# A change to a kernel

A Trainium2 kernel in raw Bass. Each change is traced through the code before it is run; then its result is given, and at the end why.

## The inputs

The reference program's inputs, by name, type and shape:

~~~text
L0_attn_x: float32 [4, 1024, 256]
L0_attn_W_DQ: float32 [256, 64]
L0_attn_W_UQ: float32 [64, 256]
L0_attn_W_QR: float32 [64, 128]
L0_attn_W_DKV: float32 [256, 64]
L0_attn_W_UK: float32 [64, 256]
L0_attn_W_UV: float32 [64, 256]
L0_attn_W_KR: float32 [256, 8]
L0_attn_W_O: float32 [256, 256]
L0_ffn_Wg: float32 [256, 8]
L0_ffn_W1: float32 [8, 256, 512]
L0_ffn_b1: float32 [8, 512]
L0_ffn_W2: float32 [8, 512, 256]
L0_ffn_b2: float32 [8, 256]
~~~

## The kernel

This version passes the check below. Parts that the changes do not touch are left out, as marked.

~~~python
from contextlib import ExitStack
import concourse.bass as bass
import numpy as np
from concourse import mybir
ALU = mybir.AluOpType
ACT = mybir.ActivationFunctionType
AX = mybir.AxisListType
F32 = mybir.dt.float32
I32 = mybir.dt.int32
U32 = mybir.dt.uint32
P = 128
B, S, D = 4, 1024, 256
HEADS, DH, DR, LAT = 16, 16, 8, 64
QUAD = 32
GROUPS = HEADS // 4
TILES = S // P
CHUNK = 512
CHUNKS = S // CHUNK
DT = D // P
QUARTER = S // 4
WEIGHT_LOADS = 8 + 2
E, TOPK, HID = 8, 2, 512
FT = HID // P
# ... lines 24 to 28 left out
TOKENS = B * S
REGION = TOKENS + P
SPARE = E * REGION
# ... lines 32 to 56 stand in the diff
         for kt in range(4 * c + 4) for hp in range(2)]
NU = len(UNITS)
PER_G = NU // GROUPS
C0 = 8
LAG = 6
S_SLOTS, P_SLOTS = 3, LAG + 2
def offset_in_chunk(c, kt):
    return max(0, kt - 4 * c) * P
def is_diag(u):
    _, c, kt, _ = UNITS[u]
# ... lines 67 to 106 left out
SCORES_AT, PROJ_RING_AT, HOLDER = score_ring()
# ... lines 108 to 110 left out
JOBS = {"proj": 8, "ot": 8, "at": 4, "wo": 4, "x1t": 4, "lg": 4, "rk": 1, "x_t": 4, "c_t": 2,
# ... lines 112 to 134 left out
    first, at = {}, 0
    for kind, n in sequence:
        first[kind, n] = at
# ... lines 138 to 150 left out
        self.n, self.reg, self.start, self.per, self.at = 0, None, 0, 0, 0
# ... lines 152 to 157 left out
        self.reg, self.start, self.per, self.at = reg, start, per, self.n
# ... lines 159 to 161 left out
def layer(nc, x, w_dq, w_uq, w_qr, w_dkv, w_uk, w_uv, w_kr, w_o, wg, w1, b1, w2, b2,
          c_ident, c_sel, c_rope, c_rope_q, c_tri, c_iota, out):
    ctx = ExitStack()
    with ctx:
        def sem(name):
            return ctx.enter_context(nc.semaphore(name))
        psum_scope = ExitStack()
        def psum(name, shape, where=None):
# ... lines 170 to 173 left out
        def sb(name, shape, dt=F32, where=None):
            return (where or keep).enter_context(nc.sbuf_tensor(name, shape, dt))
        ident = sb("ident", [P, P])
# ... lines 177 to 179 left out
        table = sb("table", [P, 2, MOE_TILES], I32)
        tile_expert = sb("tile_expert", [P, MOE_TILES])
        tail_row = sb("tail_row", [P, E], I32)
# ... lines 183 to 189 stand in the diff
        row_gate = sb("row_gate", [P, MOE_TILES])
        dest = sb("dest", [P, Y_SLOTS, 1], U32)
        dummy = sb("padding_rows", [P, Y_SLOTS, 1])
# ... lines 193 to 196 left out
        shift = sb("shift", [P, PIECES, PIECE, 1])
# ... lines 198 to 203 left out
        s_z0 = [sem(f"first_rows_loaded{m}") for m in range(4)]
        s_z = sem("z_loaded")
        s_scat = sem("x1_scattered")
        s_zero = sem("weights_zeroed")
        s_pool0 = sem("constants_set")
        s_setup = sem("weights_padded")
        s_qk = sem("scores_ready")
# ... lines 211 to 213 left out
        s_pv = sem("pv_done")
        s_acc = sem("acc_evacuated")
        ready = {k: sem(f"{k}_in_psum") for k in JOBS}
        taken = {k: sem(f"{k}_taken") for k in JOBS}
# ... lines 218 to 225 left out
        s_w = sem("expert_weights_loaded")
        tails_ready, tables_ready = sem("tail_rows_ready"), sem("tile_tables_ready")
# ... lines 228 to 235 stand in the diff
        s_y_ps, s_y = sem("expert_out_in_psum"), sem("expert_out_ready")
        s_gate = sem("expert_out_weighed")
        s_yst = [sem(f"expert_out_stored{i}") for i in range(Y_SLOTS)]
        s_dest = sem("destinations_ready")
        c_dest = sem("destination_chain")
        s_in = [sem(f"piece_loaded{i}") for i in range(PIECES)]
        s_sum = sem("piece_summed")
# ... lines 243 to 245 left out
        s_shift = sem("final_shift_ready")
        s_o = sem("out_ready")
        s_ost = sem("out_stored")
        c_fp = sem("final_pool_chain")
# ... lines 250 to 299 stand in the diff
        NT, NTHR = MOE_TILES, TOKENS // P
        EXPERT, READ = range(2)
# ... lines 302 to 308 left out
        stats = sb("stats", [P, TILES, 6], where=A)
        mv = sb("mv", [P, TILES, 2], where=A)
        rstd = sb("rstd", [P, TILES, 1], where=A)
# ... lines 312 to 315 left out
        topf = sb("topf", [P, TILES, E], where=A)
# ... lines 317 to 337 left out
        def banks_for_proj(b, n, sequence):
            if sequence is None:
                slot = PROJ_RING_AT[b, n] % S_SLOTS
# ... lines 341 to 343 left out
        x_tiles = x.rearrange("b (n t p) d -> (b n) p t d", t=2, p=P)
        x_batch = x.rearrange("b (t p) d -> b p t d", p=P)
# ... lines 346 to 348 left out
        w1_experts = w1.rearrange("e (t p) n -> e p t n", p=P)
        ps_x, ps_h, ps_y = ([scores[:, k, i, :] for i in range(2)] for k in range(3))
        with nc.Block() as block:
# ... lines 352 to 358 stand in the diff
                    sp.dma_start(x_in[:, m % 2], x_tiles[b * 4 + m]).then_inc(s_xin[m % 2], 16)
                def body(b, nxt):
                    if b >= 2:
# ... lines 362 to 368 stand in the diff
                    if nxt:
# ... lines 370 to 372 left out
                sp.dma_start(wup[0:LAT, :, :, 0:DH].rearrange("p g j d -> p (g j) d"),
                             w_uq.rearrange("k (h d) -> k h d", d=DH)).then_inc(s_up, 16)
# ... lines 375 to 387 left out
                    sp.dma_start(w2_sb[:, e], w2[e].rearrange("(t p) n -> p t n", p=P)).then_inc(s_w, 16)
# ... lines 389 to 409 stand in the diff
                        sp.wait_ge(s_xsT_ps, n - R_SLOTS + 1)
# ... lines 411 to 425 stand in the diff
                        sp.nop(nofuse=True)
                    sp.dma_start(total[:, i], pieces_in[0][i]).then_inc(s_in[i], 16)
                    sp.dma_start(others[i % RING], pieces_in[1][i]).then_inc(s_in[i], 16)
                def piece_out(i):
                    sp.wait_ge(s_o, PIECE * (i + 1))
                    sp.nop(nofuse=True)
                    sp.dma_start(out_pieces[i], total[:, i]).then_inc(s_ost, 16)
                def all_stored(tiles):
# ... lines 434 to 456 stand in the diff
                all_stored(MOE_TILES)
                for i in range(OLD_PIECES, PIECES):
# ... lines 459 to 461 left out
                sp.wait_ge(s_ost, PIECES * 16)
                sp.wait_ge(s_w, 16 * WEIGHT_LOADS)
            @block.tensor
            def _(pe):
# ... lines 466 to 478 left out
                def job(kind, n, b, sequence=None):
# ... lines 480 to 483 left out
                    elif kind == "proj":
                        first = banks_before(sequence)[kind, n]
# ... lines 486 to 495 left out
                    else:
                        key = -1 if sequence is None else banks_before(sequence)[kind, n] % (2 * S_SLOTS)
                        if key in last:
# ... lines 499 to 505 stand in the diff
                            pe.wait_ge(s_xin[n % 2], (b * 2 + n // 2 - 1) * 16)
                        for dt in range(DT):
# ... lines 508 to 550 left out
                    elif kind == "wo":
                        pe.wait_ge(taken["at"], b * 4 + n + 1)
                        for t in range(2):
                            for dt in range(DT):
                                mm = nc.tensor.matmul(misc[:, t * D:(t + 1) * D],
                                                      attn_t[:, n % 2, dt, t * P:(t + 1) * P], wo[:, dt, :],
                                                      start=dt == 0, stop=dt == DT - 1)
                    elif kind == "x1t":
                        pe.wait_ge(s_x1, b * 8 + 2 * n + 2)
# ... lines 560 to 566 stand in the diff
                        pe.wait_ge(taken["x1t"], b * 4 + n + 2)
                        for m in range(2):
                            for dt in range(DT):
                                to = QUAD * (2 * m + dt)
# ... lines 571 to 592 left out
                def qk(b, u):
                    g, c, kt, _ = UNITS[u]
                    o = offset_in_chunk(c, kt)
                    if u % PER_G in (0, C0):
                        pe.wait_ge(taken["proj"], (b * GROUPS + g) * 4 + 2 * c + 2)
                    slots_free(SCORES_AT[b, u], 2)
# ... lines 599 to 606 stand in the diff
                    g, c, kt, hp = UNITS[u]
                    o = offset_in_chunk(c, kt)
                    if g == 0:
                        pe.wait_ge(taken["v"], b * 4 + kt // 2 + 1)
# ... lines 611 to 614 left out
                    else:
# ... lines 616 to 622 stand in the diff
                def body(b, late, nxt):
                    for u in range(0, NU, 2):
# ... lines 625 to 661 left out
                def rows_t(n, first=False):
                    slot, held = n % 2, n % R_SLOTS
# ... lines 664 to 666 left out
                    for dt in range(DT):
                        mm = nc.tensor.transpose(ps_x[slot][:, dt * P:(dt + 1) * P],
                                                 xs[held][:, dt * P:(dt + 1) * P], ident[:])
                    mm.then_inc(s_xsT_ps, 1)
# ... lines 671 to 684 stand in the diff
                    slot = n % 2
                    e = pe.value_load(table[0:1, EXPERT, bass.ds(n, 1)], min_val=0, max_val=E - 1)
# ... lines 687 to 715 left out
            def _(act):
# ... lines 717 to 724 left out
                def evac(kind, n, b, sequence=None):
# ... lines 726 to 728 left out
                    if kind == "x_t":
                        if not (isinstance(b, int) and b == 0):
                            act.wait_ge(ready["kr"], b * 3)
                        to = x_t[:, :, n * 2 * P:(n + 1) * 2 * P]
                    elif kind == "c_t":
                        if not (isinstance(b, int) and b == 0):
                            act.wait_ge(ready["proj"], b * 8)
                            act.wait_ge(ready["v"], b * 4)
                        nc.scalar.copy(latent[:, n * CHUNK:(n + 1) * CHUNK], misc).then_inc(taken[kind], 1)
                        return
# ... lines 739 to 747 stand in the diff
                            act.wait_ge(ready["wo"], b * 4 + n - 1)
                        else:
                            act.wait_ge(ready["ot"], b * 8 + 7)
                        to = attn_t[:, n % 2, :, :]
                    elif kind == "x1t":
                        if n >= 2:
                            act.wait_ge(ready["lg"], b * 4 + 1)
                        to = attn_t[:, n % 2, :, :]
                    nc.scalar.copy(to, m2).then_inc(taken[kind], 1)
                def acc_out(b, n):
                    units = PER_G * (n // 2) + (C0 if n % 2 == 0 else PER_G)
                    act.wait_ge(s_pv, (b * NU + units) // 2)
                    if b * 8 + n >= 2:
                        act.wait_ge(ready["ot"], b * 8 + n - 1)
                    nc.scalar.copy(o_t[:, n % 2, :], acc[:]).then_inc(s_acc, 1)
                def router_exp(b, h=None):
# ... lines 764 to 780 stand in the diff
                            acc_out(b, 2 * (u // PER_G))
                        if u % PER_G == LAG - 1:
                            if u >= PER_G:
# ... lines 784 to 789 left out
                        if b == 0 and u - 1 in FIRST_V:
# ... lines 791 to 798 stand in the diff
                                evac(kind, n, b - 1)
                            if kind in NEXT and nxt:
                                evac(kind, n, b + 1)
                act.dma_start(ident[:], c_ident).then_inc(s_first, 16)
                act.dma_start(wdown[:, :, 0:LAT], w_dq.rearrange("(t p) n -> p t n", p=P)).then_inc(s_first, 16)
                act.dma_start(wdown[:, :, LAT:P], w_dkv.rearrange("(t p) n -> p t n", p=P)).then_inc(s_first, 16)
# ... lines 805 to 814 left out
                def rows_out(n, slot, first=False):
                    act.wait_ge(s_xsT_ps, n + 1)
                    if not first:
                        act.wait_ge(s_h_ps, n - 1)
                    nc.scalar.copy(xs_t[:, slot].rearrange("p t n -> p (t n)"), ps_x[slot][:, 0:D]).then_inc(s_xsT, 1)
                def relu_out(n, slot, first=False):
                    act.wait_ge(s_h_ps, n + 1)
                    if not first:
# ... lines 823 to 841 stand in the diff
                for kind, n in TAIL:
# ... lines 843 to 858 left out
            def _(dve):
                main, late_t = Tally(), Tally()
                def evac(kind, n, b, sequence=None):
# ... lines 862 to 865 left out
                    if kind == "kr" and n == 0:
                        nc.vector.tensor_tensor(kr_part[:], misc[:, 0:QUARTER], rope_q[:], ALU.mult
                                                ).then_inc(taken[kind], 1)
                    elif kind == "kr":
                        nc.vector.tensor_copy(kr[:, (n - 1) * CHUNK:n * CHUNK], misc).then_inc(taken[kind], 1)
                    elif kind == "proj":
                        g, c = n // 2, n % 2
                        q_bank, k_bank = banks_for_proj(b, n, sequence)
# ... lines 874 to 883 stand in the diff
                        m4 = misc.rearrange("p (i j r) -> p i j r", i=4, j=4)
                        if not (isinstance(b, int) and b == 0):
                            dve.wait_ge(ready["at"], (b - 1) * 4 + 2 * c + 2)
                        nc.vector.reciprocal(recip[:], m4[:, :, :, DH]).then_inc(c_main, 1)
# ... lines 888 to 891 left out
                        ).then_inc(taken[kind], 1)
                    elif kind == "wo":
                        if b == 0:
# ... lines 895 to 905 stand in the diff
                        for t in range(2 * n, 2 * n + 2):
                            nc.vector.bn_aggr(mv[:, t, :], stats[:, t, :]).then_inc(s_stat, 1)
                    elif kind == "lg" and n % 2 == 0:
                        nc.vector.tensor_copy(lg_t[:], misc[:, 0:2 * P]).then_inc(taken[kind], 1)
                    elif kind == "lg":
                        by = misc[:, 0:2 * P].rearrange("p (t m a q) -> p t m a q", t=2, m=2, a=DT)
                        to = lg[:, 2 * n - 2:2 * n + 2, :].rearrange("p (m t) e -> p t m e", m=2)
# ... lines 913 to 920 left out
                def step(ins):
                    ins.then_inc(c_late, 1)
                    dve.wait_ge(c_late, late_t.next())
# ... lines 924 to 964 left out
                def positions(b, h=None):
                    ts, tiles = span(h), tiles_of(h)
# ... lines 967 to 972 left out
                def send_off(b, h=None):
                    ts = span(h)
                    step(nc.vector.tensor_scalar(token[:, ts], token[:, ts], float(S), None, ALU.add))
# ... lines 976 to 985 stand in the diff
                        step(nc.vector.tensor_copy(load[:, 0, :], load[:, TILES, :]))
# ... lines 987 to 993 stand in the diff
                    o = offset_in_chunk(c, kt)
# ... lines 995 to 1011 stand in the diff
                            ahead, n = PROJ_JOBS[u - 1]
                            if b + ahead < B:
                                evac("proj", n, b + ahead)
# ... lines 1015 to 1036 left out
                        if late and u == POS_AT + 3:
                            send_off(b - 1)
# ... lines 1039 to 1046 stand in the diff
                plan_steps = Tally()
                def plan_step(ins):
# ... lines 1049 to 1164 left out
                def expert_out(n):
                    dve.wait_ge(s_y_ps, n + 1)
                    e = dve.value_load(table[0:1, EXPERT, bass.ds(n, 1)], min_val=0, max_val=E - 1)
                    nc.vector.tensor_tensor(y_raw[:, n % 2, :], ps_y[n % 2][:, 0:D], b2_sb[:, e, :], ALU.add).then_inc(s_y, 1)
                    dve.wait_ge(c_dest, 3 * n + 3)
                    dve.nop(nofuse=True)
                    dve.wait_ge(s_y, n + 1)
# ... lines 1172 to 1181 stand in the diff
                        nc.vector.bn_stats(fst[:, i, t, :], total[:, i, t, :]).then_inc(s_bn, 1)
                    dve.wait_ge(s_bn, (i + 1) * PIECE)
                    dve.nop(nofuse=True)
                    for t in range(PIECE):
                        nc.vector.bn_aggr(fmv[:, i, t, :], fst[:, i, t, :]).then_inc(s_st, 1)
                def shift_of(k, lo, hi):
                    dve.wait_ge(s_rs, k + 1)
                    dve.nop(nofuse=True)
                    nc.vector.scalar_tensor_tensor(shift[:, lo:hi], fmv[:, lo:hi, :, 0:1], -1.0, frs[:, lo:hi],
                                                   ALU.mult, ALU.mult).then_inc(s_shift, 1)
# ... lines 1192 to 1203 stand in the diff
                dve.wait_ge(s_w, 16 * WEIGHT_LOADS)
                for slot in range(Y_SLOTS):
                    nc.vector.tensor_scalar(dummy[:, slot], lane, float(slot * P), None, ALU.add).then_inc(c_main, 1)
                    v = main.next()
                dve.wait_ge(c_main, v)
                for kind, n in TAIL:
# ... lines 1210 to 1224 left out
                        plan_stage(n, True)
                    elif kind == "tile":
# ... lines 1227 to 1237 stand in the diff
                def mask(b, u):
                    _, c, kt, _ = UNITS[u]
                    o = offset_in_chunk(c, kt)
                    pool.wait_ge(s_clip, b * NU + u + 1)
# ... lines 1242 to 1245 left out
                def rstd_of(b, h=None):
                    ts = span(h)
# ... lines 1248 to 1252 left out
                def scatter(b, n, h=None):
                    k, t = n % 2, n // 2
                    if t == tiles_of(h)[0] and k == 0:
                        pool.wait_ge(s_posr, part(b, h))
                        pool.wait_ge(s_x1, part(b, h, TILES))
# ... lines 1258 to 1264 stand in the diff
                            rstd_of(b - 1)
                        if late and u in SCATTER_AT:
                            scatter(b - 1, SCATTER_AT.index(u))
                        if is_diag(u):
                            mask(b, u)
# ... lines 1270 to 1279 stand in the diff
                    slot = n % Y_SLOTS
# ... lines 1281 to 1294 left out
                def turn(n):
                    send_rows(n - 1)
# ... lines 1297 to 1306 stand in the diff
                nc.gpsimd.memset(fexpo[:], -0.5).then_inc(c_fp, 1)
                chained.next()
                for kind, n in TAIL:
                    if kind == "norm":
                        rstd_of(B - 1, n)
                    elif kind == "tile" and n >= 1:
# ... lines 1313 to 1319 stand in the diff
def constants():
    ident = np.eye(P, dtype=np.float32)
    sel = np.zeros((P, 4, P), np.float32)
    for d in range(DR):
        for j in range(4):
            for half in range(2):
                for q in range(4):
                    to = QUAD * j + DH + DR * half + d
# ... lines 1328 to 1331 left out
    rope = np.ones((P, S), np.float32)
# ... lines 1333 to 1336 left out
    rope_q = np.concatenate([rope[0:QUAD, j * QUARTER:(j + 1) * QUARTER] for j in range(4)])
# ... lines 1338 to 1345 left out
def kernel(**inputs):
# ... lines 1347 to 1351 left out
    for name, a in given.items():
        arrays[f"in_{name}_dram"] = a
        args.append(nc.dram_tensor(f"in_{name}_dram", a.shape, mybir.dt.from_np(a.dtype), kind="ExternalInput").ap())
# ... lines 1355 to 1358 left out
~~~

## The check

Each version is built for the chip and then run in the instruction-level simulator with its race detector on. The run must end, and the outputs must be finite and agree with the reference within bounds. A version can fail by a data race, a semaphore race, a deadlock, NaN or inf, wrong values, a read of memory that it has not written, or a refusal by the build. The simulator fills memory that was never written with NaN and refuses most reads of bytes that still belong to an earlier tile. The race detector takes semaphore waits and drains, with what follows from them, as order. Queue order serves between TensorE's matmuls and transposes, except in the row-tile case below; on another engine it does not order a compute instruction's write after an earlier compute instruction's read, whatever the distance. It also counts as data races, when nothing orders them, two engines on one PSUM bank and 32-partition quadrant, reads included; two matmuls from different row tiles of one tiling mode into one bank and quadrant; and two Pool instructions in which different Q7 cores both read or both write the same 16 partitions, the cores being counted from each operand's start partition. A wait on an engine's compute instruction covers its earlier compute instructions. Most reads of SBUF or PSUM bytes last written under another tensor's name are refused, padding included.

## Change 1, to the kernel above

~~~diff
--- before.py
+++ after.py
@@ -32,25 +32,21 @@
 MOE_TILES = (TOKENS * TOPK + E * (P - 1)) // P
 SECOND = ((B - 1) * S * TOPK - E * (P - 1) + P - 1) // P
 THIRD = SECOND + ((B - 1) * S * TOPK - SECOND * P + E * (P - 1)) // P
-R_SLOTS, Y_SLOTS, W1_SLOTS = 6, 4, 3
+R_SLOTS, Y_SLOTS, W1_SLOTS, W1_AHEAD = 6, 4, 12, 8
 TAIL_TILES = 24
 TAILS_AT = 20
 PIECE, PIECES = 2, TOKENS // (2 * P)
-OLD_PIECES, RING, GROUP = 3 * (TOKENS // (2 * P)) // 4, 8, 3
-LOADS_AT = {THIRD + 7: range(0, 4), THIRD + 8: range(4, 8), THIRD + 11: range(8, OLD_PIECES)}
-def for_pieces(first):
-    at = {}
-    for i in range(OLD_PIECES):
-        at.setdefault(THIRD + first + 2 * (i // GROUP) + (i % GROUP > 0), []).append(i)
-    return at
-SUMS_AT, STATS_AT = for_pieces(3), for_pieces(4)
-RSTDS_AT = {THIRD + 6 + 2 * k: k for k in range(OLD_PIECES // GROUP)}
-SHIFTS_AT = {THIRD + 8 + 2 * k: k for k in range(OLD_PIECES // GROUP)}
-OUT_AT = {THIRD + 9 + i: i for i in range(MOE_TILES - THIRD - 9)}
-LAST_BEHIND = OLD_PIECES - 2
-W1_COPIES_AT = (3 * 24 + 16, 3 * 24 + 18)
+OLD_PIECES, RING, GROUP = 3 * (TOKENS // (2 * P)) // 4, 8, 2
+EARLY = 6
+LOADS_AT = [THIRD + 7 + 3 * i // 4 for i in range(OLD_PIECES)]
+STATS_AT = {THIRD + 5 + i + i // 3: i for i in range(EARLY)}
+RSTDS_AT = {THIRD + 7 + i + i // 3: i // GROUP for i in range(1, EARLY, GROUP)}
+SHIFTS_AT = {THIRD + 9 + i + i // 3: i // GROUP for i in range(1, EARLY, GROUP)}
+OUT_AT = {THIRD + 10: 0, THIRD + 11: 1, THIRD + 13: 2, THIRD + 14: 3, THIRD + 15: 4}
+LAST_BEHIND = EARLY
+def shifts(i):
+    return i // GROUP if i < EARLY else EARLY // GROUP + i - EARLY
 ROW = D + 4
-HOME = TILES * HEADS * 17
 DUMMY = 4 * P
 ROWS_OUT = DUMMY + TOKENS
 UNITS = [(g, c, kt, hp) for g in range(GROUPS) for c in range(CHUNKS)
@@ -183,7 +179,7 @@
         w2_sb = sb("w2_sb", [P, E, FT, D])
         b1_rows = sb("b1_rows", [E * FT, P])
         b2_sb = sb("b2_sb", [P, E, D])
-        w1_sb = sb("w1_sb", [P, W1_SLOTS, DT, HID])
+        w1_sb = sb("w1_sb", [P, 4, DT * HID])
         b1_t = sb("b1_t", [P, E * FT])
         mine = sb("mine", [P, 2, 1])
         destf = sb("destf", [P, MOE_TILES])
@@ -228,8 +224,7 @@
         tails_zero = sem("region_tails_zeroed")
         c_tab = sem("table_chain")
         s_xs = [sem(f"rows_loaded{i}") for i in range(R_SLOTS)]
-        s_w1 = sem("up_weights_loaded")
-        s_copied = [sem(f"up_weights_copied{i}") for i in range(DT)]
+        s_w1 = [sem(f"up_weights_loaded{i}") for i in range(W1_SLOTS)]
         s_bias_ps, s_bias = sem("bias_t_in_psum"), sem("bias_t_ready")
         s_xsT_ps, s_xsT = sem("rows_t_in_psum"), sem("rows_t_ready")
         s_h_ps, s_hT = sem("hidden_t_in_psum"), sem("hidden_t_ready")
@@ -250,50 +245,47 @@
         c_main, c_late, c_pool = sem("dve_chain"), sem("dve_chain_late"), sem("pool_chain")
         attn_scope = ExitStack()
         A = attn_scope
-        homes = sb("homes", [P, 4 * HOME + P], where=A)
-        def home(region, at, *shape):
-            view = homes[:, region * HOME + at:region * HOME + at + int(np.prod(shape))]
-            if len(shape) == 1:
-                return view
-            if len(shape) == 2:
-                return view.rearrange("p (a b) -> p a b", a=shape[0])
-            return view.rearrange("p (a b c) -> p a b c", a=shape[0], b=shape[1])
-        w1_all = homes[:, 0:4 * HOME].rearrange("p (e k) -> p e k", e=E)[:, :, 0:DT * HID]
-        v_aug = [home(0, 0, TILES, HEADS, DH + 1), sb("values_odd", [P, TILES, HEADS, DH + 1], where=A)]
-        x_t = home(1, 0, DT, S)
-        heads = [home(2, 0, 2, S), sb("heads_odd", [P, 2, S], where=A)]
-        rope = home(3, 0, S)
-        rope_q = home(3, S, QUARTER)
-        sel = home(3, S + QUARTER, 4, P)
-        wuv = home(3, S + QUARTER + 4 * P, D)
-        wdown = home(3, S + QUARTER + 4 * P + D, DT, P)
+        heads = sb("heads", [P, 2, 2, S], where=A)
+        x_t = sb("x_t", [P, DT, S], where=A)
+        wdown = sb("wdown", [P, DT, P], where=A)
         wup = sb("wup", [P, GROUPS, 4, QUAD], where=A)
         wkr = sb("wkr", [P, DT, QUAD], where=A)
+        wuv = sb("wuv", [P, D], where=A)
         wo = sb("wo", [P, DT, D], where=A)
         wgate = sb("wgate", [P, DT, QUAD], where=A)
         lg_t = sb("lg_t", [P, 2 * P], where=A)
+        sel = sb("sel", [P, 4, P], where=A)
         tri = sb("tri", [P, 2, P], where=A)
+        rope = sb("rope", [P, S], where=A)
+        rope_q = sb("rope_q", [P, QUARTER], where=A)
         x_in = sb("x_in", [P, 2, 2, D], where=A)
         latent = sb("latent", [P, S], where=A)
         kr_part = sb("kr_part", [P, QUARTER], where=A)
         kr = sb("kr", [P, S], where=A)
+        v_aug = sb("v_aug", [P, 2, TILES, HEADS, DH + 1], where=A)
         p_sb = sb("p_sb", [P, P_SLOTS, 2, CHUNK], where=A)
         o_t = sb("o_t", [P, 2, CHUNK], where=A)
         recip = sb("recip", [P, 4, 4], where=A)
         attn = sb("attn", [P, TILES, D], where=A)
         attn_t = sb("attn_t", [P, 2, DT, 2 * P], where=A)
-        z = [sb(f"z{i}", [P, TILES, ROW], where=A) for i in range(2)]
+        z = sb("z", [P, 2, TILES, ROW], where=A)
         token = sb("token", [P, TILES, 1], where=A)
         gate_all = sb("gate_all", [P, TOPK, TILES], where=A)
         total = p_sb[:].rearrange("p a b (t d) -> p (a b) t d", d=D)
-        others = [half[:].rearrange("p t d -> p (t d)")[:, i * PIECE * D:(i + 1) * PIECE * D]
-                  .rearrange("p (t d) -> p t d", d=D) for half in z for i in range(RING // 2)]
-        late = heads[1][:].rearrange("p k n -> p (k n)")
-        h_t = late[:, 0:2 * HID].rearrange("p (i f n) -> p i f n", i=2, f=FT)
-        xs_t = late[:, 2 * HID:2 * HID + 2 * D].rearrange("p (i t n) -> p i t n", i=2, t=DT)
-        y_raw = late[:, 2 * HID + 2 * D:].rearrange("p (i n) -> p i n", i=2)
+        others = [half[:, i * PIECE * D:(i + 1) * PIECE * D].rearrange("p (t d) -> p t d", d=D)
+                  for half in (z[:, 1].rearrange("p t d -> p (t d)"), attn[:].rearrange("p t d -> p (t d)"))
+                  for i in range(RING // 2)]
+        x_t_flat = x_t[:].rearrange("p t n -> p (t n)")
+        h_t = x_t_flat[:, 0:2 * HID].rearrange("p (i f n) -> p i f n", i=2, f=FT)
+        xs_t = x_t_flat[:, 2 * HID:2 * HID + 2 * D].rearrange("p (i t n) -> p i t n", i=2, t=DT)
+        y_raw = x_t_flat[:, 2 * HID + 2 * D:].rearrange("p (i n) -> p i n", i=2)
         y = x_in[:].rearrange("p i t n -> p (i t) n")
-        xs = [row[:, i * ROW:(i + 1) * ROW] for row in (kr, latent) for i in range(R_SLOTS // 2)]
+        xs = [home[:, i * ROW:(i + 1) * ROW] for home in (kr, latent) for i in range(R_SLOTS // 2)]
+        w1_homes = [w1_sb[:, i] for i in range(4)]
+        w1_homes += [home[:, 0].rearrange(order)[:, i * DT * HID:(i + 1) * DT * HID]
+                     for home, order in ((v_aug, "p t h d -> p (t h d)"), (z, "p t d -> p (t d)")) for i in range(2)]
+        w1_homes += [heads[:, i, k] for i in range(2) for k in range(2)]
+        w1_t = [home.rearrange("p (t n) -> p t n", t=DT) for home in w1_homes]
         def piece(at, *shape):
             view = plan[:, at:at + int(np.prod(shape))]
             return view if len(shape) == 1 else view.rearrange("p (a b) -> p a b", a=shape[0])
@@ -352,7 +344,7 @@
             @block.sync
             def _(sp):
                 for m in range(4):
-                    sp.dma_start(z[0][:, 2 * m:2 * m + 2, 0:D], x_tiles[m]).then_inc(s_z0[m], 16)
+                    sp.dma_start(z[:, 0, 2 * m:2 * m + 2, 0:D], x_tiles[m]).then_inc(s_z0[m], 16)
                 def x_in_load(b, m):
                     sp.wait_ge(ready["x_t"], b * 4 + m - 1)
                     sp.nop(nofuse=True)
@@ -362,7 +354,7 @@
                         sp.wait_ge(s_scat, 256 * (b - 1))
                     sp.nop(nofuse=True)
                     if b >= 1:
-                        sp.dma_start(z[b % 2][:, :, 0:D], x_batch[b]).then_inc(s_z, 16)
+                        sp.dma_start(z[:, b % 2, :, 0:D], x_batch[b]).then_inc(s_z, 16)
                     if nxt:
                         x_in_load(b + 1, 0)
                         x_in_load(b + 1, 1)
@@ -389,21 +381,6 @@
                 sp.dma_start(b2_sb[:], b2.partition_broadcast(P)).then_inc(s_w, 16)
                 for b in range(1, B):
                     body(b, b < B - 1)
-                def load_up(e):
-                    sp.nop(nofuse=True)
-                    sp.dma_start(w1_all[:, e].rearrange("p (t n) -> p t n", t=DT), w1_experts[e]).then_inc(s_w1, 16)
-                sp.wait_ge(ready["c_t"], 2 * B)
-                sp.wait_ge(ready["kr"], 3 * (B - 1) + 1)
-                load_up(2)
-                load_up(3)
-                sp.wait_ge(s_pv, (B - 1) * (NU // 2))
-                load_up(0)
-                load_up(1)
-                sp.wait_ge(taken["proj"], 16 * B)
-                sp.wait_ge(taken["kr"], 3 * B)
-                sp.wait_ge(ready["v"], 4 * B)
-                load_up(6)
-                load_up(7)
                 def load_rows(n, slot, first=False):
                     row = sp.value_load(table[0:1, READ, bass.ds(n, 1)], min_val=0, max_val=SPARE)
                     if not first:
@@ -411,15 +388,30 @@
                         sp.wait_ge(s_gate, n - R_SLOTS + 1)
                     sp.nop(nofuse=True)
                     sp.dma_start(xs[slot], xs_d[bass.ds(row, P), :]).then_inc(s_xs[slot], 16)
+                def load_up(n, slot, first=False):
+                    e = sp.value_load(table[0:1, EXPERT, bass.ds(n, 1)], min_val=0, max_val=E - 1)
+                    if not first:
+                        sp.wait_ge(s_h_ps, n - W1_SLOTS + 1)
+                    sp.nop(nofuse=True)
+                    sp.dma_start(w1_t[slot], w1_experts[bass.ds(e, 1)].rearrange("o p t n -> p (o t) n")
+                                 ).then_inc(s_w1[slot], 16)
                 sp.wait_ge(s_zero_rows, 1)
                 sp.dma_start(xs_d[SPARE:SPARE + P, :], zero_rows).then_inc(s_spare, 16)
-                sp.wait_ge(s_qk, (B - 1) * NU + 3 * PER_G)
-                load_up(4)
-                load_up(5)
                 sp.wait_ge(tables_ready, 1)
                 sp.wait_ge(s_scat, 256 * (B - 1))
-                for n in range(R_SLOTS):
+                load_rows(0, 0, True)
+                load_up(0, 0, True)
+                load_rows(1, 1, True)
+                for n in range(1, 4):
+                    load_up(n, n, True)
+                for n in range(2, R_SLOTS):
                     load_rows(n, n, True)
+                sp.wait_ge(s_pv, (B - 1) * (NU // 2))
+                for n in range(4, 8):
+                    load_up(n, n, True)
+                sp.wait_ge(s_qk, B * NU)
+                for n in range(8, W1_SLOTS):
+                    load_up(n, n, True)
                 def piece_in(i):
                     if i >= RING:
                         sp.wait_ge(s_sum, i - RING + 1)
@@ -434,23 +426,27 @@
                     for slot in range(Y_SLOTS):
                         sp.wait_ge(s_yst[slot], 16 * len(range(slot, tiles, Y_SLOTS)))
                     sp.nop(nofuse=True)
-                for n in range(R_SLOTS, MOE_TILES):
+                for n in range(4, MOE_TILES):
+                    if n + W1_AHEAD == SECOND:
+                        sp.wait_ge(tables_ready, 2)
                     if n == SECOND:
-                        sp.wait_ge(tables_ready, 2)
                         sp.wait_ge(tails_zero, 16 * E)
                         sp.wait_ge(s_spare, 16)
                         sp.wait_ge(s_scat, 256 * B)
-                    load_rows(n, n % R_SLOTS)
+                    if n >= R_SLOTS:
+                        load_rows(n, n % R_SLOTS)
+                    if W1_SLOTS <= n + W1_AHEAD < MOE_TILES:
+                        load_up(n + W1_AHEAD, (n + W1_AHEAD) % W1_SLOTS)
                     if TAILS_AT <= n < TAILS_AT + E:
                         if n == TAILS_AT:
                             sp.wait_ge(tails_ready, 1)
                         e = n - TAILS_AT
                         row = sp.value_load(tail_row[0:1, e:e + 1], min_val=0, max_val=SPARE - P)
                         sp.dma_start(xs_d[bass.ds(row, P), :], zero_rows).then_inc(tails_zero, 16)
-                    if n in LOADS_AT:
-                        if n == THIRD + 7:
-                            all_stored(THIRD)
-                        for i in LOADS_AT[n]:
+                    if n == LOADS_AT[0]:
+                        all_stored(THIRD)
+                    for i in range(OLD_PIECES):
+                        if n == LOADS_AT[i]:
                             piece_in(i)
                 for i in range(LAST_BEHIND):
                     piece_out(i)
@@ -499,7 +495,7 @@
                             pe.wait_ge(*last[key])
                         last[key] = taken[kind], b * JOBS[kind] + n + 1
                     if kind == "x_t":
-                        rows = z[0][:, 2 * n:2 * n + 2] if b == 0 else x_in[:, n % 2]
+                        rows = z[:, 0, 2 * n:2 * n + 2] if b == 0 else x_in[:, n % 2]
                         if b == 0:
                             pe.wait_ge(s_z0[n], 16)
                         else:
@@ -560,7 +556,7 @@
                         for dt in range(DT):
                             for t in range(2):
                                 mm = nc.tensor.transpose(misc[:, (dt * 2 + t) * P:(dt * 2 + t + 1) * P],
-                                                         z[b % 2][:, 2 * n + t, dt * P:(dt + 1) * P], ident[:])
+                                                         z[:, b % 2, 2 * n + t, dt * P:(dt + 1) * P], ident[:])
                     elif kind == "lg" and n % 2 == 0:
                         if b == 0:
                             pe.wait_ge(s_setup, 6)
@@ -599,8 +595,8 @@
                     for j in range(4):
                         rows = slice(QUAD * j, QUAD * (j + 1))
                         mm = nc.tensor.matmul(scores[:, SCORES_AT[b, u + j // 2] % S_SLOTS, j % 2, o:CHUNK],
-                                              heads[g % 2][rows, 1, kt * P:(kt + 1) * P],
-                                              heads[g % 2][rows, 0, c * CHUNK + o:(c + 1) * CHUNK],
+                                              heads[rows, g % 2, 1, kt * P:(kt + 1) * P],
+                                              heads[rows, g % 2, 0, c * CHUNK + o:(c + 1) * CHUNK],
                                               start=True, stop=True)
                     mm.then_inc(s_qk, 2)
                 def pv(b, u):
@@ -616,7 +612,7 @@
                         pe.wait_ge(s_clip, b * NU + u + 2)
                     for j in range(4):
                         mm = nc.tensor.matmul(acc[QUAD * j:QUAD * j + DH + 1, o:CHUNK],
-                                              v_aug[b % 2][:, kt, 4 * g + j, :],
+                                              v_aug[:, b % 2, kt, 4 * g + j, :],
                                               p_sb[:, (u + j // 2) % P_SLOTS, j % 2, o:CHUNK],
                                               start=kt == 0, stop=kt == 4 * c + 3)
                     mm.then_inc(s_pv, 1)
@@ -671,14 +667,13 @@
                 def up(n, first=False):
                     slot, held = n % 2, n % W1_SLOTS
                     pe.wait_ge(s_xsT, n + 1)
-                    for half in range(DT):
-                        pe.wait_ge(s_copied[half], n + 1)
+                    pe.wait_ge(s_w1[held], 16 * (n // W1_SLOTS + 1))
                     if not first:
                         pe.wait_ge(s_hT, n - 1)
                     for f in range(FT):
                         for dt in range(DT):
                             mm = nc.tensor.matmul(ps_h[slot][:, f * P:(f + 1) * P],
-                                                  w1_sb[:, held, dt, f * P:(f + 1) * P], xs_t[:, slot, dt, :],
+                                                  w1_t[held][:, dt, f * P:(f + 1) * P], xs_t[:, slot, dt, :],
                                                   start=dt == 0, stop=dt == DT - 1)
                     mm.then_inc(s_h_ps, 1)
                 def down(n, first=False):
@@ -739,9 +734,9 @@
                     elif kind == "v":
                         if b >= 2:
                             act.wait_ge(s_pv, (b - 1) * (NU // 2))
-                        elif n == 0:
-                            act.wait_ge(s_pool0, 1 + 3 * b)
-                        to = v_aug[b % 2][:, 2 * n:2 * n + 2, :, 0:DH]
+                        elif b == 0 and n == 0:
+                            act.wait_ge(s_pool0, 1)
+                        to = v_aug[:, b % 2, 2 * n:2 * n + 2, :, 0:DH]
                         m2 = m2.rearrange("p t (h d) -> p t h d", d=DH)
                     elif kind == "at":
                         if n >= 2:
@@ -764,17 +759,6 @@
                     act.wait_ge(s_dexp, part(b, h))
                     nc.scalar.activation(ex[:, span(h)].rearrange("p t e -> p (t e)"),
                                          dlt[:, span(h)].rearrange("p t e -> p (t e)"), ACT.Exp).then_inc(s_eexp, 1)
-                def up_copy(n):
-                    if n == 0:
-                        act.wait_ge(s_w1, 16 * E)
-                        act.wait_ge(tables_ready, 1)
-                    if n == SECOND:
-                        act.wait_ge(tables_ready, 2)
-                    if n >= W1_SLOTS:
-                        act.wait_ge(s_h_ps, n - W1_SLOTS + 1)
-                    e = act.value_load(table[0:1, EXPERT, bass.ds(n, 1)], min_val=0, max_val=E - 1)
-                    nc.scalar.mul(w1_sb[:, n % W1_SLOTS, 1].unsqueeze(1), w1_all[:, bass.ds(e, 1), HID:2 * HID], 2.0
-                                  ).then_inc(s_copied[1], 1)
                 def body(b, late, nxt):
                     for u in range(NU):
                         if u % PER_G == C0 - 1 + LAG:
@@ -791,8 +775,6 @@
                             evac("v", FIRST_V[u - 1], 0)
                         if b == B - 1 and u - 1 in LAST_JOBS:
                             evac(*LAST_JOBS[u - 1], b)
-                        if b == B - 1 and u in W1_COPIES_AT:
-                            up_copy(W1_COPIES_AT.index(u))
                         if u - 1 in MISC_JOBS and MISC_JOBS[u - 1][0] in ACT_TAKES:
                             kind, n = MISC_JOBS[u - 1]
                             if kind in LATE and late:
@@ -823,19 +805,17 @@
                         act.wait_ge(s_y_ps, n - 1)
                     e = act.value_load(table[0:1, EXPERT, bass.ds(n, 1)], min_val=0, max_val=E - 1)
                     for f in range(FT):
-                        out = nc.scalar.activation(h_t[:, slot, f, :], ps_h[slot][:, f * P:(f + 1) * P], ACT.Relu,
+                        out = nc.scalar.activation(h_t[:, slot, f, :], ps_h[slot][:, f * P:(f + 1) * P], ACT.Relu, scale=2.0,
                                                    bias=b1_t[:, bass.ds(e * FT + f, 1)])
                     out.then_inc(s_hT, 1)
                 def piece_done(i):
-                    act.wait_ge(s_shift, i // GROUP + 1 if i < OLD_PIECES else OLD_PIECES // GROUP + i - OLD_PIECES + 1)
+                    act.wait_ge(s_shift, shifts(i) + 1)
                     for t in range(PIECE):
                         nc.scalar.activation(total[:, i, t, :], total[:, i, t, :], ACT.Identity,
                                              bias=shift[:, i, t, :], scale=frs[:, i, t, :]).then_inc(s_o, 1)
                 def turn(n):
                     if n + 1 < MOE_TILES:
                         rows_out(n + 1, (n + 1) % 2, n < 1)
-                    if n + 2 < MOE_TILES:
-                        up_copy(n + 2)
                     relu_out(n, n % 2, n < 2)
                     if n in OUT_AT:
                         piece_done(OUT_AT[n])
@@ -874,10 +854,10 @@
                         cs = slice(c * CHUNK, (c + 1) * CHUNK)
                         if not (isinstance(b, int) and b * GROUPS + g < 2):
                             dve.wait_ge(s_qk, (b * GROUPS + g - 1) * PER_G)
-                        nc.vector.tensor_tensor(heads[g % 2][:, 0, cs], q_bank, rope[:, cs], ALU.mult
+                        nc.vector.tensor_tensor(heads[:, g % 2, 0, cs], q_bank, rope[:, cs], ALU.mult
                                                 ).then_inc(taken[kind], 1)
                         dve.wait_ge(taken["kr"], b * 3 + c + 2)
-                        nc.vector.tensor_tensor(heads[g % 2][:, 1, cs], k_bank, kr[:, cs], ALU.add
+                        nc.vector.tensor_tensor(heads[:, g % 2, 1, cs], k_bank, kr[:, cs], ALU.add
                                                 ).then_inc(taken[kind], 1)
                     elif kind == "ot":
                         g, c = n // 2, n % 2
@@ -895,11 +875,11 @@
                             dve.wait_ge(s_z0[n], 16)
                         else:
                             dve.wait_ge(s_z, b * 16)
-                        zz = z[b % 2][:, 2 * n:2 * n + 2, 0:D]
+                        zz = z[:, b % 2, 2 * n:2 * n + 2, 0:D]
                         nc.vector.tensor_tensor(zz, m2, zz, ALU.add).then_inc(taken[kind], 1)
                         dve.wait_ge(taken[kind], b * 4 + n + 1)
                         for t in range(2 * n, 2 * n + 2):
-                            nc.vector.bn_stats(stats[:, t, :], z[b % 2][:, t, 0:D]).then_inc(c_late, 1)
+                            nc.vector.bn_stats(stats[:, t, :], z[:, b % 2, t, 0:D]).then_inc(c_late, 1)
                             v = late_t.next()
                         dve.wait_ge(c_late, v)
                         dve.nop(nofuse=True)
@@ -976,10 +956,10 @@
                     if not (isinstance(b, int) and b == 0):
                         dve.wait_ge(s_scat, b * 256)
                     dve.nop(nofuse=True)
-                    step(nc.vector.tensor_copy(z[b % 2][:, ts, D:D + 1], token[:, ts]))
-                    step(nc.vector.tensor_copy(z[b % 2][:, ts, D + 1:D + 2], topf[:, ts, 0:1]))
-                    step(nc.vector.tensor_copy(z[b % 2][:, ts, D + 2:D + 3], gate_all[:, 1, ts].unsqueeze(2)))
-                    step(nc.vector.tensor_tensor(z[b % 2][:, ts, D + 3:D + 4], gate_all[:, 0, ts].unsqueeze(2),
+                    step(nc.vector.tensor_copy(z[:, b % 2, ts, D:D + 1], token[:, ts]))
+                    step(nc.vector.tensor_copy(z[:, b % 2, ts, D + 1:D + 2], topf[:, ts, 0:1]))
+                    step(nc.vector.tensor_copy(z[:, b % 2, ts, D + 2:D + 3], gate_all[:, 1, ts].unsqueeze(2)))
+                    step(nc.vector.tensor_tensor(z[:, b % 2, ts, D + 3:D + 4], gate_all[:, 0, ts].unsqueeze(2),
                                                  gate_all[:, 1, ts].unsqueeze(2), ALU.subtract))
                     nc.vector.tensor_copy(pos[:, :, ts], posf[:, :, ts]).then_inc(s_posr, 1)
                     if h != 0:
@@ -987,7 +967,7 @@
                 def norm(b, t, h=None):
                     if t == tiles_of(h)[0]:
                         dve.wait_ge(s_rstd, part(b, h))
-                    nc.vector.tensor_scalar(z[b % 2][:, t, 0:D], z[b % 2][:, t, 0:D], mv[:, t, 0:1], rstd[:, t, :],
+                    nc.vector.tensor_scalar(z[:, b % 2, t, 0:D], z[:, b % 2, t, 0:D], mv[:, t, 0:1], rstd[:, t, :],
                                             ALU.subtract, ALU.mult).then_inc(s_x1, 1)
                 def clip(b, u):
                     _, c, kt, _ = UNITS[u]
@@ -995,17 +975,6 @@
                     dve.wait_ge(s_exp, b * NU + u + 1)
                     pp = p_sb[:, u % P_SLOTS, :, o:CHUNK]
                     nc.vector.tensor_scalar(pp, pp, EXP_LO, EXP_HI, ALU.max, ALU.min).then_inc(s_clip, 1)
-                def up_copy(n):
-                    if n == 0:
-                        dve.wait_ge(s_w1, 16 * E)
-                        dve.wait_ge(tables_ready, 1)
-                    if n == SECOND:
-                        dve.wait_ge(tables_ready, 2)
-                    if n >= W1_SLOTS:
-                        dve.wait_ge(s_h_ps, n - W1_SLOTS + 1)
-                    e = dve.value_load(table[0:1, EXPERT, bass.ds(n, 1)], min_val=0, max_val=E - 1)
-                    nc.vector.tensor_scalar(w1_sb[:, n % W1_SLOTS, 0].unsqueeze(1), w1_all[:, bass.ds(e, 1), 0:HID],
-                                            2.0, None, ALU.mult).then_inc(s_copied[0], 1)
                 def body(b, late, nxt):
                     for u in range(NU):
                         if u - 1 in PROJ_JOBS:
@@ -1039,8 +1008,6 @@
                         if b == B - 1 and u == BIAS_AT + 1:
                             dve.wait_ge(s_bias_ps, 1)
                             nc.vector.tensor_copy(b1_t[:], misc_bank[:, 0:E * FT]).then_inc(s_bias, 1)
-                        if b == B - 1 and u in W1_COPIES_AT:
-                            up_copy(W1_COPIES_AT.index(u))
                         if b == B - 1 and PLAN_AT <= u < PLAN_AT + PLAN_STAGES * PLAN_EVERY and (u - PLAN_AT) % PLAN_EVERY == 0:
                             plan_stage((u - PLAN_AT) // PLAN_EVERY, False)
                         clip(b, u)
@@ -1172,10 +1139,9 @@
                     nc.vector.scalar_tensor_tensor(y[:, n % Y_SLOTS, :], y_raw[:, n % 2, :], row_gate[:, n:n + 1],
                                                    xs[n % R_SLOTS][:, 0:D], ALU.mult, ALU.add).then_inc(s_gate, 1)
                 def stats_of(i):
-                    if i >= OLD_PIECES:
-                        dve.wait_ge(s_in[i], 32)
-                        dve.nop(nofuse=True)
-                        nc.vector.tensor_tensor(total[:, i], total[:, i], others[i % RING], ALU.add).then_inc(s_sum, 1)
+                    dve.wait_ge(s_in[i], 32)
+                    dve.nop(nofuse=True)
+                    nc.vector.tensor_tensor(total[:, i], total[:, i], others[i % RING], ALU.add).then_inc(s_sum, 1)
                     dve.wait_ge(s_sum, i + 1)
                     dve.nop(nofuse=True)
                     for t in range(PIECE):
@@ -1192,12 +1158,10 @@
                 def turn(n):
                     if n < MOE_TILES:
                         destinations(n)
-                    if n + 2 < MOE_TILES:
-                        up_copy(n + 2)
                     if n >= 1:
                         expert_out(n - 1)
-                    for i in STATS_AT.get(n, []):
-                        stats_of(i)
+                    if n in STATS_AT:
+                        stats_of(STATS_AT[n])
                     if n in SHIFTS_AT:
                         k = SHIFTS_AT[n]
                         shift_of(k, k * GROUP, (k + 1) * GROUP)
@@ -1227,11 +1191,11 @@
                         turn(n)
                 for n in range(TAIL_TILES, MOE_TILES + 1):
                     turn(n)
-                for i in range(OLD_PIECES, PIECES):
+                for i in range(EARLY, PIECES):
                     stats_of(i)
-                    if i > OLD_PIECES:
-                        shift_of(OLD_PIECES // GROUP + i - 1 - OLD_PIECES, i - 1, i)
-                shift_of(OLD_PIECES // GROUP + PIECES - 1 - OLD_PIECES, PIECES - 1, PIECES)
+                    if i > EARLY:
+                        shift_of(shifts(i - 1), i - 1, i)
+                shift_of(shifts(PIECES - 1), PIECES - 1, PIECES)
             @block.gpsimd
             def _(pool):
                 chain = Tally()
@@ -1258,7 +1222,7 @@
                         pool.nop(nofuse=True)
                     nc.gpsimd.indirect_dma_start(
                         out=xs_d, out_offset=bass.IndirectOffsetOnAxis(ap=pos[:, k, t:t + 1], axis=0),
-                        in_=z[b % 2][:, t, :], in_offset=None).then_inc(s_scat, 16)
+                        in_=z[:, b % 2, t, :], in_offset=None).then_inc(s_scat, 16)
                 def body(b, late):
                     for u in range(NU):
                         if late and u == RSTD_AT:
@@ -1270,10 +1234,9 @@
                 nc.gpsimd.memset(wup[:], 0.0).then_inc(s_zero, 1)
                 nc.gpsimd.memset(wkr[:], 0.0).then_inc(s_zero, 1)
                 nc.gpsimd.memset(wgate[:], 0.0).then_inc(s_zero, 1)
-                nc.gpsimd.memset(v_aug[0], 1.0).then_inc(s_pool0, 1)
+                nc.gpsimd.memset(v_aug[:], 1.0).then_inc(s_pool0, 1)
                 nc.gpsimd.memset(expo[:], -0.5).then_inc(s_pool0, 1)
                 nc.gpsimd.memset(load[:], 0.0).then_inc(s_pool0, 1)
-                nc.gpsimd.memset(v_aug[1][:], 1.0).then_inc(s_pool0, 1)
                 for b in range(B):
                     body(b, b > 0)
                 def send_rows(n):
@@ -1297,10 +1260,6 @@
                     m = n - SCATTERS_FROM
                     if 0 <= m < 2 * TILES:
                         scatter(B - 1, m, m // TILES)
-                    for i in SUMS_AT.get(n, []):
-                        pool.wait_ge(s_in[i], 32)
-                        pool.nop(nofuse=True)
-                        nc.gpsimd.tensor_tensor(total[:, i], total[:, i], others[i % RING], ALU.add).then_inc(s_sum, 1)
                     if n in RSTDS_AT:
                         k = RSTDS_AT[n]
                         rstds_of(k * GROUP, (k + 1) * GROUP)
@@ -1313,7 +1272,7 @@
                         turn(n)
                 for n in range(TAIL_TILES, MOE_TILES + 1):
                     turn(n)
-                for i in range(OLD_PIECES, PIECES):
+                for i in range(EARLY, PIECES):
                     rstds_of(i, i + 1)
         psum_scope.close()
         attn_scope.close()
~~~

### Trace

1. Hunks in order.
- Constants: `W1_SLOTS` 12, `W1_AHEAD` 8, `GROUP` 2, `EARLY` 6, new schedules, `shifts(i)`; `HOME` goes.
- Buffers: `w1_sb` becomes `[P, 4, DT * HID]`; `homes` splits into `heads`, `x_t`, `v_aug`, `rope` and others; `z` becomes one buffer.
- Semaphores: `s_w1` becomes twelve; `s_copied` goes.
- Views: `others` over `z[:, 1]` and `attn`; `h_t`, `xs_t`, `y_raw` over `x_t`; `w1_homes` over `w1_sb`, `v_aug[:, 0]`, `z[:, 0]`, `heads`.
- SP: expert preload replaced by `load_up(n, slot)` per tile; new waits and order.
- PE: index forms; `up` waits `s_w1[held]` and reads `w1_t[held]`.
- ACT: `up_copy` removed, `scale=2.0` in `relu_out`, new `piece_done` count.
- DVE: `up_copy` removed, the piece sum moved here, tail from `EARLY`.
- Pool: one `v_aug` memset, piece sums removed, tail from `EARLY`.

2. Constants. `MOE_TILES` = 9208 // 128 = 71, `SECOND` = 5255 // 128 = 41, `THIRD` = 41 + 1912 // 128 = 55. There are 16 pieces, and `OLD_PIECES` is 12. `LOADS_AT` = 62, 62, 63, 64, 65, 65, 66, 67, 68, 68, 69, 70, all inside the SP loop. Stats 0 to 5 fall at 60, 61, 62, 64, 65, 66; rstds at 63, 66, 68; shifts at 65, 68, 70; outs 0 to 4 at 65, 66, 68, 69, 70.

3. Shapes and space. `v_aug[:, 0]` has 8·16·17 = 2176 elements and `z[:, 0]` has 8·260 = 2080; two 1024-element weight homes fit in each. Each `heads[:, i, k]` is exactly 1024. `h_t` 1024, `xs_t` 512 and `y_raw` 512 fill `x_t`'s 2048. `others` takes 4·512 = 2048 of 2080 in `z[:, 1]` and all 2048 of `attn`. The replaced `homes`, odd halves and `w1_sb` held 8832 + 2176 + 2048 + 3072 = 16128 words; the new buffers hold 16896, a growth of 3072 bytes. The total needs lines left out.

4. Up-weight ring. `load_up(n)` uses slot n % 12 and `up` waits `16 * (n // W1_SLOTS + 1)`: tiles 0, 12 and 70 need 16 on slot 0, 32 on slot 0 and 96 on slot 10. Initial loads cover 0 to 11. The loop starts at n = 4 with tile 12, which waits `s_h_ps` ≥ 1, so `up(0)` has left slot 0; n = 62 loads tile 70 after `s_h_ps` ≥ 59, so `up(58)` has left slot 10. Every tile is loaded once, and `W1_SLOTS <= n + W1_AHEAD < MOE_TILES` stops the rest. Closed.

5. Do the borrowed homes still have readers? Slots 4 and 5 are batch 2's values; `sp.wait_ge(s_pv, (B - 1) * (NU // 2))` covers all pv of batches 0 to 2, and batch 3 uses `v_aug[:, 1]`. Slots 6 and 7 are `z[:, 0]`, last sent by batch 2's scatters; `sp.wait_ge(s_scat, 256 * (B - 1))` comes before, and each batch makes 16 scatters of 16. Slots 8 to 11 are `heads`, loaded after `sp.wait_ge(s_qk, B * NU)`, beyond the last score matmul. All are views of one named tensor each, so no name changes at a read.

6. `x_t` as scratch: could `rows_out` write over rows that PE still reads? ACT waits `s_xsT_ps` from a PE transpose. The batch 3 jobs reading `x_t` feed scores issued earlier on PE, and a wait on a PE instruction covers earlier ones. `h_t` and `y_raw` sit behind `s_h_ps` and `s_y_ps` likewise.

7. Removed waits. SP no longer waits `taken["proj"]`, `taken["kr"]` or `ready["v"]` before `load_rows(0..5)` fills `kr` and `latent`. Can a row load overtake a batch 3 projection still reading them? What remains is `sp.wait_ge(s_zero_rows, 1)`, `sp.wait_ge(tables_ready, 1)` and `s_scat`. The old DVE `up_copy(0)` at u = 88 waited `tables_ready` ahead of that trip's plan stage, so the first tables are due by then; the last projections must be taken before unit 72 of that body scores group 3. If the increment follows the projections on DVE, the wait covers them. `PLAN_AT` and the incrementing line are left out, so this stays a residual risk and not a finding.

8. Tables for the other readers. ACT lost its `tables_ready` waits with `up_copy`. `relu_out(n)` reads `table` after `s_h_ps` ≥ n + 1, hence after `up(n)`, hence after `s_w1`, whose DMA SP issued after `tables_ready`. For tile 41 SP waits `tables_ready` 2 at n = 33, where `n + W1_AHEAD == SECOND`, before loading its weights. Could that wait stop the plan? `load_rows(33)` comes after it, so tiles to 32 are already served, and the `TAIL` list runs before tile 24's turn on DVE. The chain closes for PE, ACT and DVE.

9. Pieces and deadlock. DVE turn 60 blocks in `stats_of(0)` on `s_in[0]`. SP at n = 62 needs `s_gate` ≥ 57 (DVE turn 57), `s_h_ps` ≥ 59, and stores of 55 tiles, which Pool sends by turn 55. None needs DVE past turn 60. Piece 2 at turn 62 needs SP n = 63 with `s_gate` ≥ 58; piece 4 at turn 65 needs n = 65 with `s_gate` ≥ 60. Piece 11 at n = 70 needs `s_sum` ≥ 4, met at turn 64. Pieces 14 and 15 need sums 7 and 8, made in DVE's tail from pieces loaded at n = 66 and 67. No cycle.

10. Order inside a piece. Pool rstd 0 at 63 follows stats 0 and 1; DVE shift 0 at 65 follows it; ACT's out 0 at 65 waits `s_shift` ≥ 1. Rstd 2 at 68 follows stats 5 at 66, and shift 2 at 70 serves out 4. `shifts(6)` = 3 and `shifts(15)` = 12, with 3 + 10 = 13 shift increments. The sum and `bn_stats` are separated by `dve.wait_ge(s_sum, i + 1)`, and `others` is reloaded only after the sum. The ACT loop finishing pieces from 5 on is left out, as is SP's end; both need to follow `OUT_AT` and `LAST_BEHIND`.

11. Is `others` free? `z[:, 1]` holds batch 3, fully scattered under `sp.wait_ge(s_scat, 256 * B)` at n = 41; `attn` was read by transposes behind those scattered rows. Loads begin at 62. Closed.

12. Small changes. relu(2·(w·x) + b) equals the old relu((2w)·x + b), exact scaling by two. The `v_aug` memset is first in `s_pool0`, and ACT's wait of 1 in batch 0 covers batch 1 also. The sum on DVE has two SBUF inputs, both starting in partition 0, so the quadrant hang of the Trainium skill's VectorE page does not arise. Nine more semaphores give a total that cannot be formed.

13. Weighing. No printed line produces a race, cycle or wrong value. The riskiest new access is the weight load into `z[:, 0]`, closed by `sp.wait_ge(s_scat, 256 * (B - 1))`. Remaining doubt lies in the order of `kr` and `latent` behind `tables_ready`, and in the unseen space total. The forecast is a pass.

Verdict before the run: it passes the check (chance of passing: 82 in 100).

### Result

The version passed the check.

## Why change 1 passed

A near version read memory that it had not written, or went out of bounds:

~~~text
RuntimeError: Attempt to read data for sbuf tensor shift (id: 26) accessed memory that's uninitialized
~~~

From that version to this one:

~~~diff
--- before.py
+++ after.py
@@ -38,5 +38,5 @@
 PIECE, PIECES = 2, TOKENS // (2 * P)
 OLD_PIECES, RING, GROUP = 3 * (TOKENS // (2 * P)) // 4, 8, 2
-EARLY = 8
+EARLY = 6
 LOADS_AT = [THIRD + 7 + 3 * i // 4 for i in range(OLD_PIECES)]
 STATS_AT = {THIRD + 5 + i + i // 3: i for i in range(EARLY)}
~~~

The delicate place is the hand-placed schedule of the final shifts. DVE runs `for n in range(TAIL_TILES, MOE_TILES + 1)`, so its last turn is 71, and a key of `SHIFTS_AT` above 71 is silently never taken. `EARLY = 6` gives keys 65, 68 and 70 for pairs 0, 1 and 2. The tail `for i in range(EARLY, PIECES)` and the `shift_of` after it then make ten single shifts, 13 increments in all. `piece_done(15)` waits `shifts(15) + 1` = 13, and every piece has its own writer.

With `EARLY = 8` the fourth key is THIRD + 9 + 7 + 2 = 73. `shift_of(3, 6, 8)` is then never issued, while the tail starts at piece 8, so nothing writes `shift` for pieces 6 and 7. The wait `act.wait_ge(s_shift, shifts(i) + 1)` for them asks for 4, which the shift of piece 8 supplies as the fourth increment. The likely reader is the ACT activation with `bias=shift[:, i, t, :]` for piece 6. This fits the message, which names `shift` but no instruction. The deciding rule, that each dictionary key must lie within the loop, comes from the code; the refusal of unwritten bytes comes from the message.

The trace in hindsight. Steps 2 and 10 decided it: shift keys 65, 68 and 70, `shifts(15)` = 12 and 13 increments all recount correctly. Neither step compared the last key with DVE's final turn, 71, which is where the near version fails. Step 13 instead named "the weight load into `z[:, 0]`" as the riskiest access, so the fragile place was only partly weighed. One statement in step 7 is false: the score line `if u % PER_G in (0, C0)` asks for only the first chunk's projections at unit 72, and the last ones are due by unit 80. Unit 80 still precedes u = 88, so the argument there does not change. Step 7, on `kr` and `latent` behind `tables_ready`, rested on left-out lines, as did the unformed totals in steps 3 and 12 and the piece order in step 10. The pass settles these for the build and the checker; it proves nothing about the chip.

To carry over. When work is scheduled through dictionaries keyed by loop turn and a constant splits early items from a tail, compute the last key against the loop's last turn, and check that every item's buffer has a writer as well as the semaphore total.
